# A change to a kernel

A Trainium2 kernel in raw Bass. Each change is traced through the code before it is run; then its result is given, and at the end why.

## The inputs

From the reference program:

~~~python
kernel_name = 'mk_seq_postln_d2_jaxref_r8_61a16f'
~~~

The reference program's inputs, by name, type and shape:

~~~text
L0_attn_hidden_states: float32 [4, 1024, 128]
L0_attn_Wq: float32 [128, 128]
L0_attn_Wk: float32 [128, 128]
L0_attn_Wv: float32 [128, 128]
L0_attn_conv_q: float32 [128, 4]
L0_attn_conv_k: float32 [128, 4]
L0_attn_conv_v: float32 [128, 4]
L0_attn_Wb: float32 [4, 128]
L0_attn_Wmix: float32 [4, 128]
L0_attn_norm_w: float32 [32]
L0_attn_Wo: float32 [128, 128]
L0_ffn_router_w: float32 [8, 128]
L0_ffn_w1: float32 [8, 256, 128]
L0_ffn_w2: float32 [8, 128, 256]
L1_attn_a_param: float32 [128]
L1_attn_w_in: float32 [8, 16, 16]
L1_attn_w_a: float32 [8, 16, 16]
L1_ffn_w1_w: float32 [512, 128]
L1_ffn_w1_s: float32 [512]
L1_ffn_w2_w: float32 [512, 128]
L1_ffn_w2_s: float32 [512]
L1_ffn_h1_w: float32 [512, 512]
L1_ffn_h1_s: float32 [512]
L1_ffn_h2_w: float32 [512, 512]
L1_ffn_h2_s: float32 [512]
L1_ffn_w3_w: float32 [128, 512]
L1_ffn_w3_s: float32 [128]
~~~

## The kernel

This version passes the check below. Parts that the changes do not touch are left out, as marked.

~~~python
from contextlib import ExitStack
import numpy as np
import concourse.bass as bass
import concourse.mybir as mybir
from concourse.alu_op_type import AluOpType as ALU
F32 = mybir.dt.float32
F32R = mybir.dt.float32r
U32 = mybir.dt.uint32
ACT = mybir.ActivationFunctionType
AX = mybir.AxisListType
B, L, D = 4, 1024, 128
NH, DK, C = 4, 32, 32
TOK = 128
NT = L // TOK
W = B * TOK
CN = TOK // C
CT = B * CN
NC = NT * CT
TAPS = 4
HALO = TAPS - 1
E, HID = 8, 256
HC = HID // 128
FF = 512
FC = FF // 128
# ... lines 25 to 29 left out
NPACK = 6
C_ID, C_MEAN, C_HEAD, C_CAUSAL, C_EYE, C_SEL = 0, 128, 256, 384, 416, 448
N_CONST = C_SEL + E
V_S1, V_S2, V_HS1, V_HS2, V_S3, V_NORM, V_AP = 0, 4, 8, 12, 16, 17, 18
V_EPS, V_L2E, N_VEC = 19, 20, 21
def build(nc, io):
    ctx = ExitStack()
    with ctx:
# ... lines 38 to 53 left out
        cst = sb("cst", [128, N_CONST])
        vec = sb("vec", [128, N_VEC])
# ... lines 56 to 60 left out
        sel = sb("sel", [40, E], F32R)
        wsm = sb("wsm", [128, 5, 128])
# ... lines 63 to 67 left out
        hst = sb("hst", [128, B])
        spv = sb("spv", [128, 12])
        gtT = sb("gtT", [64, W], F32R)
# ... lines 71 to 78 left out
        m1, m2, m3, m4 = (sb(n, [128, W]) for n in ("m1", "m2", "m3", "m4"))
# ... lines 80 to 84 left out
        tb = sb("tb", [128, B, CN, C])
        at_texp = top[0]
        texp = sb("texp", [128, 2, B, NH, C])
        spread = sb("spread", [128, 8, NH, C])
        sexp = sb("sexp", [128, B, NH, DK])
# ... lines 90 to 94 left out
        fbh = sb("fbh", [128, FC, W], F32R); fbl = sb("fbl", [128, FC, W], F32R)
# ... lines 96 to 99 left out
        wqkv = over("wqkv", [128, 3, 128], F32, temps)
        conv = over("conv", [128, 3, TAPS, 128], F32, temps + 2048)
        tmpv = over("tmpv", [128, 768], F32, temps)
        tmpg = over("tmpg", [128, 256], F32, temps + 4096)
        wtap = over("wtap", [128, 3, TAPS, 128], F32, at_wm)
        wtaph = over("wtaph", [128, 3, TAPS, 128], F32R, at_fa)
        wtapl = over("wtapl", [128, 3, TAPS, 128], F32R, at_fa + 6144)
        stg = over("stg", [128, WM], F32, at_x)
        kkc = over("kkc", [128, NC, C], F32, at_fb)
        ttc = over("ttc", [128, NC, C], F32, at_fa)
# ... lines 110 to 122 left out
        O_G, O_U, O_H1, O_H2, O_W3 = 0, FF, 2 * FF, 2 * FF + FC * FF, 2 * FF + 2 * FC * FF
# ... lines 124 to 136 left out
        S = {n: sem(n) for n in names}
# ... lines 138 to 146 left out
        CREDIT.update(qn_done=2, kq_done=3, gram_read=3, gram_done=3, ss_done=3, v_done=2, pk_stored=17, qkv_proj=4,
                      qkv_act=3)
# ... lines 149 to 151 left out
        V, A, P, G = nc.vector, nc.scalar, nc.tensor, nc.gpsimd
        def rep(ap, axis, n):
            shape = list(ap.shape)
            shape[axis] = n
            return ap.broadcast_to(shape)
        def heads(n):
            return rep(cst[:, C_HEAD:C_HEAD + 128].rearrange("p (o h c) -> p o h c", o=1, h=NH), 1, n)
        def f32(ap):
            return ap.bitcast(F32)
# ... lines 161 to 190 left out
        def _(sp):
            def load_x(t):
                sp.dma_start(xt[:, :, :], io["xh"][:, bass.ds(t * B, B), :]).then_inc(S["x_in"], 16)
            def load_tb(t):
                sp.dma_start(tb[:, :, :, :].rearrange("p b n c -> p (b n) c"),
                             io["tt"][:, bass.ds(t * CT, CT), :]).then_inc(S["tb_in"], 16)
            def load_tile(t):
                sp.wait_ge(*after("y1", t))
                load_x(t)
                sp.wait_ge(*after("o_ready", t))
                sp.dma_start(pk[:, :, 1:, :], io["pack"][:, bass.ds(t * CT, CT), :, :]).then_inc(S["pk_loaded"], 16)
                load_tb(t)
# ... lines 203 to 216 stand in the diff
            def next_x(t):
                sp.wait_ge(*after("qkv_proj", 3 * (t - 1) + 1))
                load_x(t)
            def stage1(t, s):
                if not isinstance(t, int) or t + 1 < NT:
                    load_ws(t + 1)
                if not isinstance(t, int) or t + 2 < NT:
                    next_x(t + 2)
                sp.wait_ge(*after("gram_read", 2 * t + 2))
                sp.wait_ge(*after("pk_stored", 16 * t))
                sp.dma_start(io["pack"][:, bass.ds(t * CT, CT), :, :], pks[s][:, :, 1:, :]).then_inc(S["pk_stored"], 16)
            load_ws(0)
            next_x(1)
            tiles_of_stage1(sp, stage1)
            sp.wait_ge(*after("kq_done", 2 * NT))
            sp.dma_start(stg[:, :], io["wm"]).then_inc(S["wm_in"], 16)
            sp.wait_ge(*after("qkv_proj", 3 * NT))
            load_x(0)
            sp.wait_ge(*after("pk_stored", 16 * NT))
            sp.dma_start(pk[:, :, 1:, :], io["pack"][:, 0:CT, :, :]).then_inc(S["pk_loaded"], 16)
# ... lines 237 to 243 stand in the diff
                if a is not None and (not isinstance(a, int) or a < NT - 1):
                    load_tile(a + 1)
                if l is not None:
                    store_out(l)
            schedule(sp, dense, tails)
            sp.wait_ge(*after("out_stored", 16 * NT))
        @block.tensor
        def _(pe):
            def mm(out, lhsT, rhs, start=True, stop=True, skip=False):
                return P.matmul(out, lhsT, rhs, start=start, stop=stop, skip_group_check=skip)
            def mm3(out, wh, wl, xh, xl, start=True, stop=True):
                mm(out, wh, xl, start=start, stop=False)
                mm(out, wl, xh, start=False, stop=False)
                return mm(out, wh, xh, start=False, stop=stop)
            def flat(ap):
                return ap.rearrange("p h c -> p (h c)")
            def project(t, s):
                pe.wait_ge(S["x_in"], 16 * t + 16)
                pe.wait_ge(*after("bt_ready", t))
                mm(by_seq(bank[3][:, :]), wsm[:, 0, :], xv).then_inc(S["beta_proj"], 1)
                pe.wait_ge(S["xt_ready"], t + 1)
                for m in range(3):
                    pe.wait_ge(*after("qkv_act", 3 * (t - 1) + m + 1))
                    for k in range(TAPS):
                        i = mm3(by_seq(bank[m][:, :]), wtaph[:, m, k, :], wtapl[:, m, k, :],
                                xsh[s][:, :, k:k + TOK], xsl[s][:, :, k:k + TOK], start=k == 0, stop=k == TAPS - 1)
# ... lines 270 to 284 left out
            pe.wait_ge(S["w_in"], 32)
            pe.wait_ge(S["wtap_done"], 1)
            def stage1(t, s):
                squares(t, s)
                if not isinstance(t, int) or t + 1 < NT:
                    project(t + 1, 1 - s)
                gram(t, s)
            project(0, 0)
            tiles_of_stage1(pe, stage1)
            pe.wait_ge(*after("gram_read", 2 * NT))
            for g in range(8):
                if g >= 2:
                    pe.wait_ge(S["kkt_read"], g - 1)
                for j in range(4):
                    i = P.transpose(bank[g % 2][:, j * 128:(j + 1) * 128], kkc[:, :, 4 * g + j], ident)
                i.then_inc(S["kkt_done"], 1)
# ... lines 301 to 303 left out
            for g in range(8):
                if g >= 2:
                    pe.wait_ge(S["tt_read"], g - 1)
# ... lines 307 to 309 left out
            pe.wait_ge(S["tt_read"], 8)
            pe.wait_ge(S["s_zero"], 1)
# ... lines 312 to 314 left out
            def mean_product(n, t, src, bk):
                pe.wait_ge(*after("y" + n, t + 1))
                mm(bank[bk][:, :], mean_w, src[:, :]).then_inc(S["mu" + n], 1)
            def var_product(n, t, src, bk):
                pe.wait_ge(S["sq" + n], t + 1)
                mm(bank[bk][:, :], mean_w, src[:, :]).then_inc(S["var" + n], 1)
            def delta_wu(t, n):
# ... lines 322 to 324 left out
                for b in range(B):
                    i = mm(bank[0][:, b * 64:(b + 1) * 64], flat(texp[:, n % 2, b, :, :]),
# ... lines 327 to 355 left out
            def gate_rows(t, e):
                pe.wait_ge(*after("gt_ready", t + 1))
                pe.wait_ge(*after("gb_ready", E * t + e))
                mm(bank[7][:, :], sel[0:40, e:e + 1].broadcast_to([40, 128]), gtT[0:40, :]).then_inc(S["gbp_done"], 1)
# ... lines 360 to 369 left out
            def dense(m, a, f):
# ... lines 371 to 374 left out
                for e in range(E):
# ... lines 376 to 384 left out
                    if f is not None and e == 1:
                        mean_product("4", f, f1, 3)
                    if a is not None and e == 4:
# ... lines 388 to 390 left out
                        mm(by_seq(bank[3][:, :]), wsm[:, 1, :], xv).then_inc(S["mixl_done"], 1)
# ... lines 392 to 395 left out
                    if f is not None and e == E - 1:
                        if a is not None:
                            pe.wait_ge(*after("mix_act", a + 1))
                        var_product("4", f, f2, 3)
# ... lines 400 to 408 left out
            def glu(f, c):
                o = 4 + 2 * (c % 2)
                pe.wait_ge(*after("g_act", FC * f + max(c - 1, 0)))
                g, u = O_G + c * 128, O_U + c * 128
# ... lines 413 to 420 stand in the diff
                        pe.wait_ge(S["h1_act"], FC * f + p + 1)
                    w = base + c * FF + p * 128
                    i = mm3(bank[4 + p][:, :], wfh[:, w:w + 128], wfl[:, w:w + 128], xh[:, c, :], xl[:, c, :],
                            start=c == 0, stop=c == FC - 1)
                    if c == FC - 1:
                        i.then_inc(S[done], 1)
            def tails(f, m, a, l):
# ... lines 428 to 432 left out
                if m is not None:
                    mean_product("2", m, m1, 0)
# ... lines 435 to 445 left out
                if m is not None:
                    var_product("2", m, m2, 1)
                if f is not None:
# ... lines 449 to 451 left out
                    hidden(f, 0, O_H1, fah, fal, "fa_ready", "h1_done")
                    pe.wait_ge(*after("glu_f", FC * f + FC))
                if a is not None:
# ... lines 455 to 457 left out
                    mm(bank[3][:, :], wsm[:, 2, :], a3[:, :]).then_inc(S["wo_done"], 1)
                if m is not None:
                    pe.wait_ge(S["x2"], m + 1)
                    mm(bank[0][:, :], wsm[:, 3, :], x2[:, :]).then_inc(S["lru_proj"], 1)
                    mm(bank[1][:, :], wsm[:, 4, :], x2[:, :]).then_inc(S["lru_proj"], 1)
                if a is not None:
                    pe.wait_ge(S["ors_done"], 2 * a + 2)
                    mean_product("1", a, a1, 2)
                if f is not None:
                    hidden(f, 2, O_H1, fah, fal, "fa_ready", "h1_done")
# ... lines 468 to 482 stand in the diff
                    pe.wait_ge(S["gate_ready"], a + 1)
# ... lines 484 to 491 stand in the diff
                    pe.wait_ge(*after("d3", m + 1))
                    pe.wait_ge(*after("rs3", 2 * m + 1))
            schedule(pe, dense, tails)
        @block.scalar
# ... lines 496 to 504 stand in the diff
                for m in range(3):
                    dst = act_kqv[s][m]
                    act.wait_ge(*after("qkv_proj", 3 * t + m + 1))
                    act.wait_ge(*(after("kq_done", 2 * (t - 1)) if m < 2 else after("v_done", t - 1)))
                    A.activation(dst[:, :], bank[m][:, :], ACT.Silu).then_inc(S["qkv_act"], 1)
                    if m < 2:
                        act.wait_ge(*after("qkv_act", 3 * t + m + 1))
                        act.wait_ge(*after("ss_done", 2 * (t - 1)))
                        A.activation(squ[s][m][:, :], dst[:, :], ACT.Square).then_inc(S["sq_done"], 1)
                act.wait_ge(*after("beta_proj", t + 1))
                act.wait_ge(*after("beta_tmp", t))
                A.activation(gb[:, 0, :], bank[3][:, :], ACT.Tanh, scale=0.5).then_inc(S["bt_ready"], 1)
                for m in range(2):
                    act.wait_ge(*after("ss_done", 2 * t + m + 1))
                    act.wait_ge(*after("kq_done", 2 * (t - 1)))
                    A.activation(rnorm[s][m], bank[4 + m][:, :], ACT.Ln, bias=l2e).then_inc(S["rs_ln"], 1)
                for m in range(2):
                    act.wait_ge(*after("rs_ln", 2 * t + m + 1))
# ... lines 523 to 529 stand in the diff
                             ACT.Copy).then_inc(S["kkt_read"], 1)
            act.wait_ge(S["wm_in"], 16)
            act.wait_ge(*after("pk_stored", 16 * NT))
            act.wait_ge(*after("v_done", NT))
            for g in range(2):
                c = slice(g * WM // 2, (g + 1) * WM // 2)
                A.activation(wmh[:, c], stg[:, c], ACT.Copy).then_inc(S["wm_hi"], 1)
            def square(n, t, src, dst):
                act.wait_ge(*after("d" + n, t + 1) if n in "134" else (S["d" + n], t + 1))
                A.activation(dst[:, :], src[:, :], ACT.Square).then_inc(S["sq" + n], 1)
            def rstd_ln(n, t, bk, dst):
                act.wait_ge(S["var" + n], t + 1)
                A.activation(dst[:, :], bank[bk][:, :], ACT.Ln, bias=eps).then_inc(S["rs" + n], 1)
            def rstd_exp(n, t, dst):
                act.wait_ge(*after("rs" + n, 2 * t + 1) if n in "34" else (S["rs" + n], 2 * t + 1))
                A.activation(dst[:, :], dst[:, :], ACT.Exp, scale=-0.5).then_inc(S["rs" + n], 1)
            def dense(m, a, f):
                for e in range(E):
                    if m is not None:
# ... lines 549 to 554 left out
                        A.activation(hf[:, 0, :], bank[4][:, :], ACT.Gelu).then_inc(S["gelu_done"], 1)
                        act.wait_ge(*after("dn_done", E * m + max(e - 1, 0)))
                        A.activation(fbh[:, s, :], bank[4][:, :], ACT.Gelu).then_inc(S["gelu_done"], 1)
# ... lines 558 to 561 left out
                        A.activation(hf[:, 1, :], bank[5][:, :], ACT.Gelu).then_inc(S["gelu_done"], 1)
                        act.wait_ge(S["gbp_done"], k + 1)
                        act.wait_ge(*after("yg_ready", E * m + max(e - 1, 0)))
                        A.activation(gb[:, e % 2, :], bank[7][:, :], ACT.Copy).then_inc(S["gb_ready"], 1)
                    if a is not None and e == 5:
                        act.wait_ge(S["mixl_done"], a + 1)
                        act.wait_ge(*after("x1", a))
                        A.activation(a4[:, :], bank[3][:, :], ACT.Tanh, scale=0.5).then_inc(S["mix_act"], 1)
                    if f is not None and e == 3:
                        square("4", f, f1, f2)
            def silu(f, c):
                act.wait_ge(S["g_done"], FC * f + c + 1)
                act.wait_ge(*after("glu_f", FC * f + max(c - 1, 0)))
                A.activation(gb[:, c % 2, :], bank[4 + 2 * (c % 2)][:, :], ACT.Silu,
                             scale=vec[:, V_S1 + c:V_S1 + c + 1]).then_inc(S["g_act"], 1)
            def gelu(f, o, done, acted, v, free, n):
                act.wait_ge(S[done], FC * f + o + 1 + (1 if done in START else 0))
# ... lines 579 to 586 left out
            def gelu2(f, o):
                if o < 2:
                    gelu(f, o, "h2_done", "h2_act", V_HS2, "fb_ready", FC * f + 3 + o)
                else:
                    gelu(f, o, "h2_done", "h2_act", V_HS2, "f2_ready", FC * f + o - 1)
            def tails(f, m, a, l):
                F_, M_, A_, L_ = f is not None, m is not None, a is not None, l is not None
# ... lines 594 to 596 left out
                if A_:
                    act.wait_ge(*after("o_ready", a + 1))
                    A.activation(a2[:, :], a1[:, :], ACT.Square).then_inc(S["osq_done"], 1)
# ... lines 600 to 606 left out
                if A_:
                    act.wait_ge(S["oss_done"], a + 1)
                    A.activation(a5[:, :], bank[2][:, :], ACT.Ln, scale=1.0 / DK, bias=eps).then_inc(S["ors_done"], 1)
# ... lines 610 to 613 left out
                if A_:
                    act.wait_ge(S["ors_done"], 2 * a + 1)
                    A.activation(a5[:, :], a5[:, :], ACT.Exp, scale=-0.5).then_inc(S["ors_done"], 1)
# ... lines 617 to 620 left out
                if F_:
                    gelu1(f, 0)
                    gelu1(f, 1)
                if M_:
                    act.wait_ge(S["x2"], m + 1)
                    act.wait_ge(S["lru_proj"], 2 * m + 1)
                    A.activation(m1[:, :], bank[0][:, :], ACT.Tanh, scale=0.5).then_inc(S["lru_t"], 1)
                    act.wait_ge(S["lru_proj"], 2 * m + 2)
                    A.activation(m2[:, :], bank[1][:, :], ACT.Tanh, scale=0.5).then_inc(S["lru_t"], 1)
                if A_:
                    square("1", a, a1, a2)
                if A_ or M_:
                    A.preload_act_table_set(LN_EXP)
                if M_:
                    act.wait_ge(S["lru_t"], 2 * m + 2)
                    A.activation(m4[:, :], m2[:, :], ACT.Exp, scale=spv[:, 11:12], bias=spv[:, 11:12])\
                        .then_inc(S["lru_a"], 1)
                    A.activation(m3[:, :], m2[:, :], ACT.Exp, scale=spv[:, 10:11], bias=spv[:, 10:11])\
                        .then_inc(S["lru_a"], 1)
                    act.wait_ge(S["lru_m"], m + 1)
                    A.activation(m4[:, :], m4[:, :], ACT.Ln, scale=-1.0).then_inc(S["lru_l"], 1)
                    act.wait_ge(S["lru_l"], m + 1)
                    A.activation(m4[:, :], m4[:, :], ACT.Exp, scale=0.5).then_inc(S["lru_mult"], 1)
# ... lines 644 to 646 left out
                if F_:
                    gelu1(f, 2)
                    gelu1(f, 3)
                if M_:
                    square("3", m, m1, m2)
                if F_:
                    gelu2(f, 0)
                    gelu2(f, 1)
# ... lines 655 to 679 stand in the diff
                    pool.wait_ge(*after("gram_done", 2 * t + g - 1))
                    G.tensor_tensor(kspread[g][:, :, :, :], rep(pks[s][:, g * 8:(g + 1) * 8, SK:SK + 1, :], 2, NH),
                                    heads(8), ALU.mult).then_inc(S["kexp_done"], 1)
                pool.wait_ge(S["ws_hi"], t + 1)
                cs = bass.ds(t * WCH, WCH)
                G.tensor_tensor(wfl[:, cs], ws[:, :], f32(wfh[:, cs]), ALU.subtract).then_inc(S["ws_lo"], 1)
# ... lines 686 to 688 left out
            for j in range(C - 1):
                n, k = C - 1 - j, j + 1
                a = rep(apm[:, j, 3:4, j + 1:C].rearrange("p h (i o) -> p h i o", o=1), 3, k)
                r = rep(tpm[:, 3:4, j:j + 1, 0:k], 2, n)
                m = tmpg[:, 0:n * k].rearrange("p (h i k) -> p h i k", h=1, i=n)
                if j:
                    pool.wait_ge(S["tg_step"], j)
                G.tensor_tensor(m, a, r, ALU.mult).then_inc(S["tg_mul"], 1)
                pool.wait_ge(S["tg_mul"], j + 1)
                o = tpm[:, 3:4, j + 1:C, 0:k]
                G.tensor_tensor(o, o, m, ALU.subtract).then_inc(S["tg_step"], 1)
# ... lines 700 to 708 stand in the diff
                    if m is not None:
                        k = E * m + e
                        pool.wait_ge(S["hi1"], k + 1)
                        s = (e % 2) * HC + 1
                        G.tensor_tensor(fbl[:, s, :], hf[:, 1, :], f32(fbh[:, s, :]), ALU.subtract)\
                            .then_inc(S["lo1"], 1)
                        if e:
# ... lines 716 to 720 left out
                            G.tensor_tensor(acc[:, :], (x1 if e == 1 else acc)[:, :], yg[:, (e - 1) % 2, :], ALU.add)\
# ... lines 722 to 724 left out
            def tails(f, m, a, l):
                if f is not None:
                    for c in range(FC):
                        pool.wait_ge(S["glu_hi"], FC * f + c + 1)
                        G.tensor_tensor(fal[:, c, :], hf[:, c % 2, :], f32(fah[:, c, :]), ALU.subtract)\
                            .then_inc(S["fa_ready"], 1)
                    for o in range(FC):
                        pool.wait_ge(S["h1_hi"], FC * f + o + 1)
                        G.tensor_tensor(fbl[:, o, :], hf[:, o % 2, :], f32(fbh[:, o, :]), ALU.subtract)\
                            .then_inc(S["fb_ready"], 1)
                    for o in range(FC):
                        pool.wait_ge(S["h2_hi"], FC * f + o + 1)
                        G.tensor_tensor(fal[:, o, :], hf[:, o % 2, :], f32(fah[:, o, :]), ALU.subtract)\
                            .then_inc(S["f2_ready"], 1)
                if a is not None and (not isinstance(a, int) or a < NT - 1):
                    t_spread(a + 1, 0)
                    t_spread(a + 1, 1)
            t_spread(0, 0)
            t_spread(0, 1)
            schedule(pool, dense, tails)
# ... lines 745 to 779 stand in the diff
                V.tensor_copy(xsh[s][:, :, :], xt[:, :, :]).then_inc(S["xt_hi"], 1)
                dve.wait_ge(S["xt_hi"], t + 1)
                tt(xsl[s][:, :, :], xt[:, :, :], f32(xsh[s][:, :, :]), ALU.subtract).then_inc(S["xt_ready"], 1)
            def stage1(t, s):
                p = pks[s]
# ... lines 785 to 787 left out
                for m, src in enumerate((k, q)):
                    dve.wait_ge(*after("rs_act", 2 * t + m + 1))
                    tt(p[:, :, SK + m, :], by_chunk(src[:, :]), by_chunk(rnorm[s][m]), ALU.mult)\
                        .then_inc(S["kq_done"], 1)
                dve.wait_ge(*after("kq_done", 2 * t + 1))
                V.transpose(p[:, :, SKT, :], p[:, :, SK, :]).then_inc(S["qn_done"], 1)
                dve.wait_ge(*after("qkv_act", 3 * t + 3))
                V.transpose(p[:, :, SVT, :], by_chunk(v[:, :])).then_inc(S["kv_tok"], 1)
                V.tensor_copy(p[:, :, SV, :], by_chunk(v[:, :])).then_inc(S["v_done"], 1)
                dve.wait_ge(*after("bt_ready", t + 1))
                V.transpose(yg[:, 0, :], gb[:, 0, :]).then_inc(S["beta_tmp"], 1)
                dve.wait_ge(*after("beta_tmp", t + 1))
                ts(beta_tok[:, bass.ds(t * CT, CT)], yg[:, 0, 0:W:C], 0.5, 0.5, ALU.mult, ALU.add)\
                    .then_inc(S["beta_tok_done"], 1)
                if not isinstance(t, int) or t + 2 < NT:
                    split_x(t + 2, s)
                dve.wait_ge(S["beta_tok_done"], t + 1)
                for g in range(2):
                    bk = bank[6 + g][:, :].rearrange("p (c s i) -> p c s i", c=8, s=2)
                    dve.wait_ge(*after("gram_done", 2 * t + g + 1))
                    tt(p[:, g * 8:(g + 1) * 8, SATT, :], bk[:, :, 1, :],
                       rep(causal.rearrange("p (o i) -> p o i", o=1), 1, 8), ALU.mult)
                    tt(kkc[:, bass.ds(t * CT + g * 8, 8), :], bk[:, :, 0, :],
                       rep(beta_tok[:, bass.ds(t * CT + g * 8, 8)].rearrange("p (c o) -> p c o", o=1), 2, C),
# ... lines 812 to 818 stand in the diff
            for h in range(NH):
                i = V.memset(opt[:, h * C:C * NH * C:NH * C + 1], 1.0)
            i.then_inc(S["tinit"], 1)
            dve.wait_ge(S["kkt_read"], 8)
            dve.wait_ge(S["tinit"], 2)
            for j in range(C - 1):
                n, k = C - 1 - j, j + 1
                a = rep(apm[:, j, 0:3, j + 1:C].rearrange("p h (i o) -> p h i o", o=1), 3, k)
                r = rep(tpm[:, 0:3, j:j + 1, 0:k], 2, n)
# ... lines 828 to 830 left out
                tt(m, a, r, ALU.mult).then_inc(S["tv_mul"], 1)
                dve.wait_ge(S["tv_mul"], j + 1)
                o = tpm[:, 0:3, j + 1:C, 0:k]
                tt(o, o, m, ALU.subtract).then_inc(S["tv_step"], 1)
            for g in range(8):
                dve.wait_ge(S["tt_done"], g + 1)
                tt(ttc[:, :, 4 * g:4 * g + 4].rearrange("p c i -> p i c"),
                   bank[g % 2][:, :].rearrange("p (i c) -> p i c", i=4),
                   rep(beta_tok[:, :].rearrange("p (o c) -> p o c", o=1), 1, 4), ALU.mult).then_inc(S["tt_read"], 1)
            def centre(n, t, buf, bk):
                dve.wait_ge(S["mu" + n], t + 1)
                tt(buf[:, :], buf[:, :], bank[bk][:, :], ALU.subtract).then_inc(S["d" + n], 1)
            def scale(n, t, buf, rs, out):
                dve.wait_ge(*after("rs" + n, 2 * t + 2) if n in "34" else (S["rs" + n], 2 * t + 2))
                return tt(out[:, :], buf[:, :], rs[:, :], ALU.mult)
            def delta_spread(t, n):
# ... lines 847 to 849 left out
                tt(spread[:, :, :, :], rep(bank[0][:, 0:256].rearrange("p (s o c) -> p s o c", s=8, o=1), 2, NH),
                   heads(8), ALU.mult).then_inc(S["wu_ready"], 1)
            def delta_qp(t, n):
# ... lines 853 to 855 left out
                tt(qpc[:, :, 0, :], pk[:, n:CT:CN, SQ, :], bk[:, :, 0, :], ALU.subtract).then_inc(S["qp_step"], 1)
                tt(qpc[:, :, 1, :], rep(eye.rearrange("p (o c) -> p o c", o=1), 1, B), bk[:, :, 1, :],
                   ALU.subtract).then_inc(S["qp_step"], 1)
# ... lines 859 to 867 left out
            def gated(m, e):
# ... lines 869 to 872 left out
                tt(yg[:, e % 2, :], bank[6][:, :], gb[:, e % 2, :], ALU.mult).then_inc(S["yg_ready"], 1)
            def dense(m, a, f):
                if a is not None:
                    delta_spread(a, 0)
                for e in range(E):
                    if m is not None:
# ... lines 879 to 882 left out
                        tt(fbl[:, s, :], hf[:, 0, :], f32(fbh[:, s, :]), ALU.subtract).then_inc(S["lo0"], 1)
                        dve.wait_ge(*after("gelu_done", 3 * k + 3))
                        V.tensor_copy(fbh[:, s + 1, :], hf[:, 1, :]).then_inc(S["hi1"], 1)
# ... lines 886 to 892 left out
                    if e == 0:
                        x = m - 1 if m is not None else f + 1 if f is not None else NT
                        if not isinstance(x, int) or 0 <= x < NT:
                            if f is not None:
                                dve.wait_ge(*after("y4", f + 1))
                            scale("3", x, m1, m3, x3).then_inc(S["x3_hi"], 1)
                            dve.wait_ge(S["x3_hi"], 2 * x + 1)
                            V.tensor_copy(x3h[:, :], x3[:, :]).then_inc(S["x3_hi"], 1)
                            dve.wait_ge(S["x3_hi"], 2 * x + 2)
                            tt(x3l[:, :], x3[:, :], f32(x3h[:, :]), ALU.subtract).then_inc(S["x3_ready"], 1)
# ... lines 903 to 908 left out
                if a is not None:
                    vT = pk[:, :, SV, :]
                    dve.wait_ge(*after("o_copied", CN * a + CN))
                    tt(by_chunk(a3[:, :]), by_chunk(oT[:, :]), vT, ALU.subtract).then_inc(S["mix_o"], 1)
                    dve.wait_ge(*after("mix_act", a + 1))
                    dve.wait_ge(S["mix_o"], 2 * a + 1)
                    stt(a3[:, :], a4[:, :], 1.0, a3[:, :], ALU.add, ALU.mult).then_inc(S["mix_o"], 1)
                    dve.wait_ge(S["mix_o"], 2 * a + 2)
                    stt(by_chunk(a1[:, :]), by_chunk(a3[:, :]), 0.5, vT, ALU.mult, ALU.add).then_inc(S["o_ready"], 1)
                if m is not None:
# ... lines 919 to 921 left out
                    tt(m1[:, :], acc[:, :], yg[:, (E - 1) % 2, :], ALU.add).then_inc(S["y2"], 1)
            def tails(f, m, a, l):
                F_, M_, A_, L_ = f is not None, m is not None, a is not None, l is not None
                def glu(c):
# ... lines 926 to 931 left out
                    stt(hf[:, c % 2, :], bank[5 + 2 * (c % 2)][:, :], vec[:, V_S2 + c:V_S2 + c + 1],
                        gb[:, c % 2, :], ALU.mult, ALU.mult).then_inc(S["glu_f"], 1)
                    dve.wait_ge(*after("glu_f", k + 1))
                    V.tensor_copy(fah[:, c, :], hf[:, c % 2, :]).then_inc(S["glu_hi"], 1)
                def hi(o, acted, done, dst, used, n):
                    dve.wait_ge(S[acted], FC * f + o + 1)
                    dve.wait_ge(*after(used, n))
                    V.tensor_copy(dst[:, o, :], hf[:, o % 2, :]).then_inc(S[done], 1)
                def hi1(o):
                    if F_:
                        hi(o, "h1_act", "h1_hi", fbh, "h2_done", FC * f)
# ... lines 943 to 953 left out
                if A_:
                    dve.wait_ge(S["ors_done"], 2 * a + 2)
                    stt(a3[:, :], a1[:, :], vec[:, V_NORM:V_NORM + 1], a5[:, :], ALU.mult, ALU.mult)\
                        .then_inc(S["og_done"], 1)
                if M_:
                    scale("2", m, m1, m3, x2).then_inc(S["x2"], 1)
                if L_:
                    scale("4", l, f1, f3, f1).then_inc(S["x4"], 1)
                hi1(0)
                hi1(1)
                if A_:
                    dve.wait_ge(S["wo_done"], a + 1)
                    tt(by_seq(a1[:, :]), by_seq(bank[3][:, :]), xv, ALU.add).then_inc(S["y1"], 1)
                    centre("1", a, a1, 2)
                if M_:
                    dve.wait_ge(S["lru_t"], 2 * m + 1)
                    stt(m1[:, :], m1[:, :], 1.0, x2[:, :], ALU.add, ALU.mult).then_inc(S["lru_gx"], 1)
                    dve.wait_ge(S["lru_a"], 2 * m + 1)
                    ts(m4[:, :], m4[:, :], 1.0, -1e-19, ALU.subtract, ALU.min).then_inc(S["lru_m"], 1)
                    dve.wait_ge(S["lru_mult"], m + 1)
                    dve.wait_ge(S["lru_gx"], m + 1)
                    stt(m1[:, :], m1[:, :], 0.5, m4[:, :], ALU.mult, ALU.mult).then_inc(S["lru_b"], 1)
                    dve.wait_ge(S["lru_b"], m + 1)
                    dve.wait_ge(*after("hst_ready", m))
                    for b in range(B):
                        c = slice(b * TOK, (b + 1) * TOK)
                        i = V.tensor_tensor_scan(m2[:, c], m3[:, c], m1[:, c], hst[:, b:b + 1], ALU.mult, ALU.add)
                    i.then_inc(S["lru_scan"], 1)
                    dve.wait_ge(S["lru_scan"], m + 1)
                    V.tensor_copy(hst[:, :], m2[:, TOK - 1:W:TOK]).then_inc(S["hst_ready"], 1)
                    tt(m1[:, :], m2[:, :], x2[:, :], ALU.add).then_inc(S["y3"], 1)
                if A_:
                    dve.wait_ge(*after("gelu_done", 3 * E * a))
                    scale("1", a, a1, a4, x1).then_inc(S["x1_hi"], 1)
                    dve.wait_ge(S["x1_hi"], 2 * a + 1)
                    V.tensor_copy(x1h[:, :], x1[:, :]).then_inc(S["x1_hi"], 1)
# ... lines 990 to 998 stand in the diff
                        .then_inc(S["lg_ready"], 1)
                    dve.wait_ge(*after("lg_ready", a + 1))
                    V.memset(mf[:, :, :], 0.0)
                    for b in range(B):
                        i = V.max(mx[:, b, :], lg[:, b, :])
                    i.then_inc(S["tk1"], 1)
                    dve.wait_ge(S["tk1"], a + 1)
                    tt(gw[:, :, 1], mx[:, :, 0], mx[:, :, 1], ALU.subtract).then_inc(S["tk3"], 1)
                    for b in range(B):
                        i = V.max_index(mi[:, b, :], mx[:, b, :], lg[:, b, :])
                    i.then_inc(S["tk2"], 1)
                    dve.wait_ge(S["tk2"], a + 1)
                    V.tensor_copy(mf[:, :, :], mi[:, :, 0:2]).then_inc(S["tk4"], 1)
                    dve.wait_ge(S["tk4"], a + 1)
                    for s in range(2):
                        i = tt(gt2[:, :, s, :], rep(iota[:, :].rearrange("p (o e) -> p o e", o=1), 1, B),
                               rep(mf[:, :, s:s + 1], 2, E), ALU.is_equal)
# ... lines 1016 to 1018 left out
                if A_:
                    dve.wait_ge(S["th_done"], a + 1)
                    ts(gw[:, :, 1], gw[:, :, 0], -0.5, 0.5, ALU.mult, ALU.add).then_inc(S["tk6"], 1)
                    dve.wait_ge(S["tk6"], 2 * a + 1)
                    ts(gw[:, :, 0], gw[:, :, 0], 0.5, 0.5, ALU.mult, ALU.add).then_inc(S["tk6"], 1)
                    dve.wait_ge(S["tk6"], 2 * a + 2)
                    dve.wait_ge(S["tk5"], a + 1)
                    for s in range(2):
                        i = tt(gt2[:, :, s, :], gt2[:, :, s, :], rep(gw[:, :, s:s + 1], 2, E), ALU.mult)
                    i.then_inc(S["tk7"], 1)
                    dve.wait_ge(S["tk7"], a + 1)
                    tt(gate[:, :, :], gt2[:, :, 0, :], gt2[:, :, 1, :], ALU.add).then_inc(S["gate_ready"], 1)
                hi2(2)
                hi2(3)
                if A_:
                    dve.wait_ge(S["gtp_done"], a + 1)
                    V.tensor_copy(gtT[0:E, :], bank[3][0:E, :]).then_inc(S["gt_hi"], 1)
                    dve.wait_ge(S["gt_hi"], a + 1)
                    tt(gtT[32:32 + E, :], bank[3][0:E, :], f32(gtT[0:E, :]), ALU.subtract).then_inc(S["gt_ready"], 1)
            schedule(dve, dense, tails)
def _layout(a):
    f = lambda n: np.asarray(a[n], dtype=np.float32)
    T = lambda m: np.ascontiguousarray(m.T)
    x = f("L0_attn_hidden_states")
    xp = np.pad(x, ((0, 0), (HALO, 0), (0, 0)))
    xh = np.stack([xp[b, t * TOK:t * TOK + TOK + HALO].T for t in range(NT) for b in range(B)], axis=1)
    order = ("k", "q", "v")
    wqkv = np.stack([f(f"L0_attn_W{m}").T for m in order], axis=1)
    conv = np.stack([np.broadcast_to(f(f"L0_attn_conv_{m}").T[None], (128, TAPS, 128)) for m in order], axis=1)
    rep = lambda m: np.repeat(m, DK, axis=0).T
# ... lines 1049 to 1054 left out
    wsm = np.stack([rep(f("L0_attn_Wb")), rep(f("L0_attn_Wmix")), f("L0_attn_Wo").T,
                    blocks(f("L1_attn_w_in")), blocks(f("L1_attn_w_a"))], axis=1)
    p = np.arange(128)
    cst = np.zeros((128, N_CONST), np.float32)
# ... lines 1059 to 1065 left out
    vec = np.zeros((128, N_VEC), np.float32)
# ... lines 1067 to 1072 left out
    vec[:, V_NORM] = np.tile(f("L0_attn_norm_w"), NH)
# ... lines 1074 to 1084 left out
def program(nc, ins):
    io = {n: nc.dram_tensor(f"in_{n}", v.shape, F32, kind="ExternalInput").ap() for n, v in ins.items()}
    io["out"] = nc.dram_tensor("out_0", (128, NT * W), F32, kind="ExternalOutput").ap()
    io["pack"] = nc.dram_tensor("pack", (128, NC, NPACK - 1, C), F32, kind="Internal").ap()
    io["tt"] = nc.dram_tensor("tt", (128, NC, C), F32, kind="Internal").ap()
# ... lines 1090 to 1099 left out
~~~

## The check

Each version is built for the chip and then run in the instruction-level simulator with its race detector on. The run must end, and the outputs must be finite and agree with the reference within bounds. A version can fail by a data race, a semaphore race, a deadlock, NaN or inf, wrong values, a read of memory that it has not written, or a refusal by the build. The simulator fills memory that was never written with NaN and refuses most reads of bytes that still belong to an earlier tile.

## Change 1, to the kernel above

~~~diff
--- before.py
+++ after.py
@@ -203,14 +203,14 @@
             def store_out(t):
                 sp.wait_ge(*after("x4", t + 1))
                 sp.dma_start(io["out"][:, bass.ds(t * W, W)], f1[:, :]).then_inc(S["out_stored"], 16)
-            sp.dma_start(cst[:, :], io["cst"]).then_inc(S["cst_in"], 16)
             sp.dma_start(wqkv[:, :, :], io["wqkv"]).then_inc(S["conv_in"], 16)
             sp.dma_start(conv[:, :, :, :], io["conv"]).then_inc(S["conv_in"], 16)
+            load_x(0)
+            sp.dma_start(wsm[:, :, :], io["wsm"]).then_inc(S["w_in"], 16)
             sp.dma_start(vec[:, :], io["vec"]).then_inc(S["w_in"], 16)
-            sp.dma_start(wsm[:, :, :], io["wsm"]).then_inc(S["w_in"], 16)
+            sp.dma_start(cst[:, :], io["cst"]).then_inc(S["cst_in"], 16)
             sp.dma_start(wr[:, :], io["wr"]).then_inc(S["fw_in"], 16)
             sp.dma_start(iota[:, :], io["iota"]).then_inc(S["fw_in"], 16)
-            load_x(0)
             def load_ws(t):
                 sp.wait_ge(*after("ws_lo", t))
                 sp.dma_start(ws[:, :], io["wf"][:, bass.ds(t * WCH, WCH)]).then_inc(S["ws_in"], 16)
@@ -237,7 +237,6 @@
             sp.wait_ge(S["tt_read"], 8)
             sp.dma_start(io["tt"], ttc[:, :, :]).then_inc(S["tt_stored"], 16)
             sp.wait_ge(S["tt_stored"], 16)
-            load_tb(0)
             def dense(m, a, f):
                 pass
             def tails(f, m, a, l):
@@ -413,8 +412,8 @@
                 mm3(bank[o][:, :], wfh[:, g:g + 128], wfl[:, g:g + 128], x3h[:, :], x3l[:, :]).then_inc(S["g_done"], 1)
                 pe.wait_ge(*after("glu_f", FC * f + max(c - 1, 0)))
                 mm3(bank[o + 1][:, :], wfh[:, u:u + 128], wfl[:, u:u + 128], x3h[:, :], x3l[:, :]).then_inc(S["u_done"], 1)
-            def hidden(f, o, base, xh, xl, ready, done):
-                for c, p in [(c, p) for c in range(FC - 1) for p in (o, o + 1)] + [(FC - 1, o), (FC - 1, o + 1)]:
+            def hidden(f, o, base, xh, xl, ready, done, chunks=range(FC)):
+                for c, p in [(c, p) for c in chunks for p in (o, o + 1)]:
                     if o == 0 and p == 0:
                         pe.wait_ge(*after(ready, FC * f + c + 1))
                     if base == O_H2 and c == 0:
@@ -468,15 +467,19 @@
                 if a is not None:
                     var_product("1", a, a2, 3)
                 if f is not None:
-                    hidden(f, 0, O_H2, fbh, fbl, "fb_ready", "h2_done")
+                    hidden(f, 0, O_H2, fbh, fbl, "fb_ready", "h2_done", range(2))
+                if m is not None:
+                    pe.wait_ge(S["lru_t"], 2 * m + 2)
+                    mean_product("3", m, m1, 0)
                 if a is not None:
                     pe.wait_ge(*after("x1", a + 1))
                     for b in range(B):
                         i = mm(bank[2][:, b * E:(b + 1) * E], x1[:, b * TOK:(b + 1) * TOK], wr[:, :])
                     i.then_inc(S["r_done"], 1)
+                if f is not None:
+                    hidden(f, 0, O_H2, fbh, fbl, "fb_ready", "h2_done", range(2, FC))
                 if m is not None:
-                    pe.wait_ge(S["lru_t"], 2 * m + 2)
-                    mean_product("3", m, m1, 0)
+                    var_product("3", m, m2, 1)
                 if f is not None:
                     hidden(f, 2, O_H2, fbh, fbl, "fb_ready", "h2_done")
                 if a is not None:
@@ -484,8 +487,6 @@
                     for b in range(B):
                         i = mm(bank[3][0:E, b * TOK:(b + 1) * TOK], gate[:, b, :], ident)
                     i.then_inc(S["gtp_done"], 1)
-                if m is not None:
-                    var_product("3", m, m2, 1)
                 if f is not None:
                     pe.wait_ge(S["h2_act"], FC * f + FC)
                 if m is not None:
@@ -496,9 +497,6 @@
         def _(act):
             eps = vec[:, V_EPS:V_EPS + 1]
             l2e = vec[:, V_L2E:V_L2E + 1]
-            act.wait_ge(S["w_in"], 32)
-            act.wait_ge(S["sp_step"], 1)
-            A.activation(spv[:, 1:2], spv[:, 0:1], ACT.Exp, scale=-1.0).then_inc(S["sp_step"], 1)
             act.wait_ge(S["wtap_f"], 1)
             A.activation(wtaph[:, :, :, :], wtap[:, :, :, :], ACT.Copy).then_inc(S["wtap_hi"], 1)
             def stage1(t, s):
@@ -523,7 +521,10 @@
                     A.activation(rnorm[s][m], rnorm[s][m], ACT.Exp, scale=-0.5).then_inc(S["rs_act"], 1)
                 act.wait_ge(S["ws_in"], 16 * t + 16)
                 A.activation(wfh[:, bass.ds(t * WCH, WCH)], ws[:, :], ACT.Copy).then_inc(S["ws_hi"], 1)
+            act.wait_ge(S["w_in"], 32)
             tiles_of_stage1(act, stage1)
+            act.wait_ge(S["sp_step"], 1)
+            A.activation(spv[:, 1:2], spv[:, 0:1], ACT.Exp, scale=-1.0).then_inc(S["sp_step"], 1)
             for g in range(8):
                 act.wait_ge(S["kkt_done"], g + 1)
                 A.activation(apm[:, 4 * g:4 * g + 4, :, :].rearrange("p j h i -> p (j h i)"), bank[g % 2][:, :],
@@ -655,25 +656,19 @@
                 if A_:
                     act.wait_ge(S["tk3"], a + 1)
                     A.activation(gw[:, :, 0], gw[:, :, 1], ACT.Tanh, scale=0.5).then_inc(S["th_done"], 1)
-                if F_:
-                    gelu2(f, 2)
-                    gelu2(f, 3)
                 if M_:
                     A.preload_act_table_set(LN_EXP)
                     rstd_ln("3", m, 1, m3)
                     rstd_exp("3", m, m3)
+                if F_:
+                    gelu2(f, 2)
+                    gelu2(f, 3)
             schedule(act, dense, tails)
         @block.gpsimd
         def _(pool):
             for name, n in CREDIT.items():
                 pool.sem_inc(S[name], n)
             pool.wait_ge(S["cst_in"], 16)
-            pool.wait_ge(S["conv_in"], 32)
-            G.tensor_tensor(wtap[:, :, :, :], rep(wqkv[:, :, :].rearrange("p m (o n) -> p m o n", o=1), 2, TAPS),
-                            conv[:, :, :, :], ALU.mult).then_inc(S["wtap_f"], 1)
-            pool.wait_ge(S["wtap_hi"], 1)
-            G.tensor_tensor(wtapl[:, :, :, :], wtap[:, :, :, :], f32(wtaph[:, :, :, :]), ALU.subtract)\
-                .then_inc(S["wtap_done"], 1)
             def stage1(t, s):
                 for g in range(2):
                     pool.wait_ge(*after("kq_done", 2 * t + 1))
@@ -700,9 +695,14 @@
             pool.wait_ge(S["wm_hi"], 2)
             G.tensor_tensor(wml[:, :], stg[:, :], f32(wmh[:, :]), ALU.subtract).then_inc(S["wm_lo"], 1)
             def t_spread(a, n):
-                pool.wait_ge(S["tb_in"], 16 * a + 16)
+                if isinstance(a, int) and a == 0:
+                    pool.wait_ge(S["tt_read"], 8)
+                    src = ttc[:, 0:CT, :].rearrange("p (b n) c -> p b n c", b=B)
+                else:
+                    pool.wait_ge(S["tb_in"], 16 * a)
+                    src = tb
                 pool.wait_ge(*after("m2_done", CN * a + max(n - 1, 0)))
-                G.tensor_tensor(texp[:, n % 2, :, :, :], rep(tb[:, :, n:n + 1, :], 2, NH), heads(B), ALU.mult)\
+                G.tensor_tensor(texp[:, n % 2, :, :, :], rep(src[:, :, n:n + 1, :], 2, NH), heads(B), ALU.mult)\
                     .then_inc(S["texp_ready"], 1)
             def dense(m, a, f):
                 for e in range(E):
@@ -745,35 +745,11 @@
         @block.vector
         def _(dve):
             tt, ts, stt = V.tensor_tensor, V.tensor_scalar, V.scalar_tensor_tensor
-            dve.wait_ge(S["cst_in"], 16)
-            V.tensor_copy(sel[0:40, :], cst[0:40, C_SEL:C_SEL + E])
-            V.memset(f32(gtT[:, :]), 0.0)
-            V.memset(sexp[:, :, :, :], 0.0)
-            V.memset(hst[:, :], 0.0).then_inc(S["s_zero"], 1)
-            dve.wait_ge(S["w_in"], 32)
-            n_sp = [0]
-            ap = vec[:, V_AP:V_AP + 1]
-            def sp_op(i):
-                i.then_inc(S["sp_step"], 1)
-                n_sp[0] += 1
-                dve.wait_ge(S["sp_step"], n_sp[0])
-            col = lambda k: spv[:, k:k + 1]
-            stt(col(0), ap, -1.0, ap, ALU.mult, ALU.max).then_inc(S["sp_step"], 1)
-            n_sp[0] = 2
-            dve.wait_ge(S["sp_step"], 2)
-            sp_op(ts(col(2), col(1), 2.0, None, ALU.add))
-            sp_op(V.reciprocal(col(3), col(2)))
-            sp_op(tt(col(4), col(1), col(3), ALU.mult))
-            sp_op(tt(col(5), col(4), col(4), ALU.mult))
-            sp_op(ts(col(6), col(5), 1.0 / 17, 1.0 / 15, ALU.mult, ALU.add))
-            for k in (13, 11, 9, 7, 5, 3, 1):
-                sp_op(tt(col(7), col(6), col(5), ALU.mult))
-                sp_op(ts(col(6), col(7), 1.0 / k, None, ALU.add))
-            sp_op(tt(col(7), col(6), col(4), ALU.mult))
-            sp_op(ts(col(8), ap, 0.0, None, ALU.max))
-            sp_op(stt(col(9), col(7), 2.0, col(8), ALU.mult, ALU.add))
-            sp_op(ts(col(10), col(9), -4.0, None, ALU.mult))
-            sp_op(ts(col(11), col(9), -8.0, None, ALU.mult))
+            dve.wait_ge(S["conv_in"], 32)
+            tt(wtap[:, :, :, :], rep(wqkv[:, :, :].rearrange("p m (o n) -> p m o n", o=1), 2, TAPS),
+               conv[:, :, :, :], ALU.mult).then_inc(S["wtap_f"], 1)
+            dve.wait_ge(S["wtap_hi"], 1)
+            tt(wtapl[:, :, :, :], wtap[:, :, :, :], f32(wtaph[:, :, :, :]), ALU.subtract).then_inc(S["wtap_done"], 1)
             def split_x(t, s):
                 dve.wait_ge(S["x_in"], 16 * t + 16)
                 dve.wait_ge(*after("qkv_proj", 3 * (t - 1)))
@@ -812,7 +788,36 @@
                        ALU.mult).then_inc(S["gram_read"], 1)
             split_x(0, 0)
             split_x(1, 1)
+            dve.wait_ge(S["cst_in"], 16)
+            V.tensor_copy(sel[0:40, :], cst[0:40, C_SEL:C_SEL + E])
+            V.memset(f32(gtT[:, :]), 0.0)
+            V.memset(sexp[:, :, :, :], 0.0)
+            V.memset(hst[:, :], 0.0).then_inc(S["s_zero"], 1)
             tiles_of_stage1(dve, stage1)
+            dve.wait_ge(S["w_in"], 32)
+            n_sp = [0]
+            ap = vec[:, V_AP:V_AP + 1]
+            def sp_op(i):
+                i.then_inc(S["sp_step"], 1)
+                n_sp[0] += 1
+                dve.wait_ge(S["sp_step"], n_sp[0])
+            col = lambda k: spv[:, k:k + 1]
+            stt(col(0), ap, -1.0, ap, ALU.mult, ALU.max).then_inc(S["sp_step"], 1)
+            n_sp[0] = 2
+            dve.wait_ge(S["sp_step"], 2)
+            sp_op(ts(col(2), col(1), 2.0, None, ALU.add))
+            sp_op(V.reciprocal(col(3), col(2)))
+            sp_op(tt(col(4), col(1), col(3), ALU.mult))
+            sp_op(tt(col(5), col(4), col(4), ALU.mult))
+            sp_op(ts(col(6), col(5), 1.0 / 17, 1.0 / 15, ALU.mult, ALU.add))
+            for k in (13, 11, 9, 7, 5, 3, 1):
+                sp_op(tt(col(7), col(6), col(5), ALU.mult))
+                sp_op(ts(col(6), col(7), 1.0 / k, None, ALU.add))
+            sp_op(tt(col(7), col(6), col(4), ALU.mult))
+            sp_op(ts(col(8), ap, 0.0, None, ALU.max))
+            sp_op(stt(col(9), col(7), 2.0, col(8), ALU.mult, ALU.add))
+            sp_op(ts(col(10), col(9), -4.0, None, ALU.mult))
+            sp_op(ts(col(11), col(9), -8.0, None, ALU.mult))
             dve.wait_ge(S["kkt_done"], 8)
             V.memset(opt[:, :], 0.0).then_inc(S["tinit"], 1)
             dve.wait_ge(S["tinit"], 1)
@@ -990,9 +995,9 @@
                     dve.wait_ge(S["x1_hi"], 2 * a + 2)
                     tt(x1l[:, :], x1[:, :], f32(x1h[:, :]), ALU.subtract).then_inc(S["x1"], 1)
                 hi1(2)
-                hi1(3)
                 if M_:
                     centre("3", m, m1, 0)
+                hi1(3)
                 if A_:
                     dve.wait_ge(S["r_done"], a + 1)
                     V.tensor_copy(lg[:, :, :], bank[2][:, 0:B * E].rearrange("p (b e) -> p b e", b=B))\
~~~

### Trace

1. Hunks in order.
- SP start: `cst` now loads after `wqkv`, `conv`, `load_x(0)`, `wsm` and `vec`. Semaphores touched are `conv_in`, `x_in`, `w_in`, `cst_in`.
- SP: `load_tb(0)` goes (`tb`, `tb_in`).
- PE: `hidden` gains `chunks`. The second hidden layer for o=0 is split 2+2 (banks 4, 5). `mean_product("3")` (bank 0) and `var_product("3")` (bank 1) move up.
- ACT: the `spv` Exp moves behind stage 1, and the `w_in` wait moves behind the wtap copy. `gelu2(2)` and `gelu2(3)` move behind rstd 3.
- Pool: `wtap` and `wtapl` leave. `t_spread(0, n)` reads `ttc` after `tt_read` 8; other tiles wait `tb_in` 16*a.
- DVE: takes over `wtap` and `wtapl`. The `cst_in` wait, `sel` and the memsets move behind both `split_x` calls, and the `spv` chain moves behind stage 1. `centre("3")` precedes `hi1(3)`.

2. `hidden` split. The old list was c=0..3 by p=(o, o+1), the same as `range(FC)`. The first call issues c=0,1 on banks 4 and 5, with start only at c=0. The second issues c=2,3 with stop at c=3, and only there increments `h2_done`. Matmuls in between hit banks 0 and 2. A start flag clears only its own bank's has_written bits, by the Trainium skill's PSUM page, so the sums in banks 4 and 5 survive. The `fb_ready` waits of 1, 2, 3, 4 above FC*f remain for p=0.

3. Can the tails deadlock?
- PE waits `fb_ready` 1 and 2, fed by `hi1(0)` and `hi1(1)`, both early on DVE. It then does mean 3, which needs `y3`; that comes before `hi1(2)` on DVE.
- DVE runs `hi1(2)`, then `centre("3")` on `mu3`, then `hi1(3)`. PE needs `fb_ready` 3 and 4 only after issuing mean 3 and the router product, whose `x1` is already made.
- ACT runs `gelu1(2)`, `gelu1(3)`, square 3, then `gelu2(0)`. PE's var 3 waits `sq3`, which does not need `h2_done`. No cycle.
- ACT's tanh on `tk3` stays before `rstd_ln("3")`, so `gate_ready` does not depend on the moved gelus. PE then waits `h2_act` FC*f+4, which needs `h2_done` for o=2, issued before the gate product.

4. Banks 0 and 1. Mean 3 writes bank 0 after `lru_t` 2m+2, when both tanh reads are over. Var 3 writes bank 1, guarded by the same wait earlier in PE's stream. `centre` reads bank 0 after `mu3`. `m3` is rewritten by the Ln only after `var3`, hence after the scan that read it. Closed.

5. ACT tables. `gelu2(2)` now follows `preload_act_table_set(LN_EXP)`. The Trainium skill's ScalarE page says a compiler pass places a load before each activation needing one, so this costs a switch rather than a value.

6. `t_spread(0, n)`. `ttc` is [128,128,32]; its first CT=16 chunks reshape to (4,4,32), the same order `load_tb` gives `tb`. DVE writes it and increments `tt_read` to 8, which Pool waits on.
- Tile 1 waits `tb_in` 16, supplied by the first remaining `load_tb(1)`; tile 7 waits 112 from seven loads. The counts agree.
- `ttc` overlays `fah` and `fal`, first rewritten in the first tails with f, after tile 0's delta work consumed `texp`. The schedule body is left out, but f follows m follows a. `tt_stored` is awaited by SP before later tile loads.

7. `wtap` on DVE. `conv_in` 32 covers `wqkv` and `conv`. `wtap_f` 1 goes to ACT, `wtap_hi` 1 returns, then `wtap_done` releases PE. `split_x(0)` follows. `split_x(1)` needs `x_in` 32, whose `next_x(1)` needs PE's first projection; PE already has `wtap_done` and `xt_ready` 1. No hang.

8. `spv`. DVE's stt gives `sp_step` 1, ACT's Exp gives 2, and both sit after stage 1 and before the kkt phase. ACT reads columns 10 and 11 only in tails, behind DVE results that follow the chain. `vec` is still guarded by `w_in` 32 before ACT's first bias use. Closed.

9. Who still orders the `cst` load before its readers?
- Pool: `pool.wait_ge(S["cst_in"], 16)` stays before `heads(8)`. Closed.
- DVE: the wait is before `stage1`, hence before `causal`. Closed.
- PE: printed waits before stage 1 are `w_in` 32 and `wtap_done` 1. Before, `wtap_done` came from Pool after `cst_in` 16, so PE inherited it. Now DVE raises it after `conv_in` 32 only.

10. What does PE read from `cst` first? `squares(0, 0)` turns `squ` into per-head sums in banks 4 and 5 (`rnorm` is Ln of `bank[4 + m]`, then Exp with -0.5). That sum across partitions within a head needs the block matrix that `C_HEAD` names. The body is in lines 270 to 284, left out, so both the operand and any wait of its own are unseen.

11. Can `cst_in` reach PE another way before `squares(0, 0)`?
- `x_in` 16 comes from a DMA issued before `cst`.
- `xt_ready` 1 comes from `split_x(0, 0)`, ahead of DVE's `cst_in` wait.
- `sq_done` comes from ACT, whose chain is `wtap_f`, `w_in`, `qkv_proj` and credits. Pool adds the credits before its own `cst_in` wait.
- `w_in` 32 counts `wsm` and `vec` only. The Trainium skill's DMA page says DMAs from one queue are not complete in order, and `cst` is issued after them in any case.

No printed edge remains. PE's read at t=0 is then unordered with the DMA write of `cst`.

12. Later PE readers: they follow `gram(0)`, which waits `kexp_done`, which Pool raises after `cst_in`. `ident` follows `gram_read`, which DVE raises after `cst_in`. Only `squares` at the first tile is exposed.

13. Weighing. Steps 2 to 8 find the reordering sound, with the new `ttc` read closed by `tt_read` 8. The removed Pool block took with it PE's only printed link to `cst_in`, and `squares(0, 0)` very probably reads the head matrix before any other link. A race detector that goes by semaphores would report it regardless of timing. The doubt is the unprinted body, which may hold its own wait. The forecast is a data race on `cst`.

Verdict before the run: it fails with a data race (chance of passing: 40 in 100).

### Result

The version failed with a data race.

~~~text
RaceCondition: Single-core race (core 0)
READ(cst_49) without proper synchronization with prior op WRITE(cst_49) that updates cst_in to 16, but this READ only waited on cst_in >= 0. The prior op is SDMA packets on HWDGE queue of SP (qSPDynamicHW) engines 0,1,2,3,4,5,6,7,8,9,10,11,12,13,14,15 (#5 on engine 0).
Prior Instruction I-135 :  SP DMACopy out=[dt.float32@cst_49_set:[[456, 128], [1, 456]]] in=[dt.float32@in_cst_set:[[456, 128], [1, 456]]] queue=qSPDynamicHW mode=Copy oob_is_err=True cce_op=AluOpType.bypass single_packet=False ant_dge_precooked=True  update:S[cst_in]+=16
Current Instruction I-366 :  PE Matmult wait:S[rs_ln]>=R[PE_tmp_363] out=[dt.float32@bank4_set:[[512, 128], [1, 512]]] in=[dt.float32@a1_77_set:[[512, 128], [1, 512]], dt.float32@cst_49_set+256:[[456, 128], [1, 128]]] start_tensor_calc=True stop_tensor_calc=True tile_size=(128, 128) tile_position=(0, 0)  update:S[ss_done]++1
~~~

## Trying a fix

Steps 9 to 11 found this fault. The message's read is PE's I-366 into `bank4`, with `cst` at offset 256, which is `C_HEAD`; the unsynchronized write is SP's I-135. PE holds `cst_in` >= 0 and needs 16. One wait between `project(0, 0)` and stage 1 supplies it and leaves the first projection ahead of it.

~~~diff
--- before.py
+++ after.py
@@ -290,4 +290,5 @@
                 gram(t, s)
             project(0, 0)
+            pe.wait_ge(S["cst_in"], 16)
             tiles_of_stage1(pe, stage1)
             pe.wait_ge(*after("gram_read", 2 * NT))
~~~

`cst_in` has one printed increment, 16 from the whole `cst` load, so the wait covers every later PE read of `cst`. SP issues that load before `next_x(1)` waits for PE, and it depends on nothing PE does after the wait, so no cycle appears. The risk is a second race hidden by this early stop, most likely in the reordered tails or the `ttc` read, whose schedule is not printed; the printed waits there look complete. Chance of passing: 83 in 100.

The patched version passed the check.

The pass confirms that the one missing edge was `cst_in` to PE, and in the simulator finds no second fault; the patched version was not run on a chip. The patch cures the fault. It gives up no part of the change: `project(0, 0)` may still run before `cst` lands, and the reader named in the message needed the wait anyway. Putting the wait before `project(0, 0)` would also be sound, but would give up that overlap.

## Why change 1 failed

The rule, from the Trainium skill's DMA page: a reader is ordered behind a DMA by a wait, its own or inherited, on the full completion count. In the kernel before the change, Pool ran `pool.wait_ge(S["cst_in"], 16)` before it built `wtapl`, so PE inherited that count through `wtap_done`. DVE also ran its `dve.wait_ge(S["cst_in"], 16)` before `split_x(0, 0)`, so PE inherited the count a second time through `xt_ready`. The change removed both links: it moved the `wtap` block to DVE and put DVE's `cst_in` wait behind both `split_x` calls. On a chip nothing orders the read either, so stale constants are possible.

The trace in hindsight. Steps 9 to 11 decided it.

Step 9 is false in "printed waits before stage 1 are `w_in` 32 and `wtap_done` 1". `project(0, 0)` also waits there on `x_in` 16 and `xt_ready` 1, among others. Step 11 covers these two and the conclusion stands.

Step 13 is false in "PE's only printed link to `cst_in`". Before the change `xt_ready` was a second printed link, because DVE waited for `cst_in` 16 before `split_x(0, 0)`. Removing the Pool block alone would have left that link in place; the later place of DVE's wait removed it.

Step 10 inferred the `C_HEAD` operand from names, as the body of `squares` is left out; the message confirms the operand and that PE had no wait of its own on `cst_in`. Step 12 rests on the left-out body of `gram`, and step 6 on the left-out schedule and overlay lines.

The pass of the patched version supports step 6 and the no-hang findings in the simulator. It does not test step 12, because the added wait stands before stage 1 and so orders every later read of `cst` by PE as well.

To carry over. When a signal moves to another engine, or a wait moves behind a signal on its own engine, list the DMA counts that the signal used to carry. Then check that each consumer that relied on it still has the full count, by its own wait or by an inherited one, before its first read.
